# A change to a kernel

A Trainium2 kernel in raw Bass. Each change is traced through the code before it is run; then its result is given, and at the end why.

## The inputs

From the reference program:

~~~python
kernel_name = 'mk_xattn_ffn_d1_seqx_r4_953d0d'
~~~

The reference program's inputs, by name, type and shape:

~~~text
x: float32 [16, 256, 256]
fside_BxSxS_0: float32 [16, 256, 256]
ctx_1024: float32 [16, 256, 256]
L0_xattn_Wq: float32 [256, 256]
L0_xattn_bq: float32 [256]
L0_xattn_Wk: float32 [256, 256]
L0_xattn_bk: float32 [256]
L0_xattn_Wv: float32 [256, 256]
L0_xattn_bv: float32 [256]
L0_xattn_Wp: float32 [256, 256]
L0_xattn_bp: float32 [256]
L0_ffn_w_router: float32 [256, 8]
L0_ffn_w_gating: float32 [256, 8]
L0_ffn_w_gate: float32 [8, 256, 1024]
L0_ffn_w_up: float32 [8, 256, 1024]
L0_ffn_w_down: float32 [8, 1024, 256]
~~~

## The kernel

This version passes the check below. Parts that the changes do not touch are left out, as marked.

~~~python
from contextlib import ExitStack
import concourse.bass as bass
from concourse import mybir
ALU = mybir.AluOpType
ACT = mybir.ActivationFunctionType
AX = mybir.AxisListType
F32 = mybir.dt.float32
F32R = mybir.dt.float32r
F16 = mybir.dt.float16
BF16 = mybir.dt.bfloat16
P = 128
SLOTS = 4
# ... lines 13 to 15 left out
def kernel_body(nc, x, ctx1, ctx2, Wq, bq, Wk, bk, Wv, bv, Wp, bp, w_router, w_gating,
                              w_gate, w_up, w_down, out):
    B, N, D = x.shape
    E, _, F = w_gate.shape
    HD = 16
    H = D // HD
    QT = N // P
    KC = 4
# ... lines 24 to 30 stand in the diff
    HS = SLOTS * HD
    VW = 3 * HD + 1
    OCT = 8
    NOCT = STEPS // OCT
    DVE_LOW = (1, 3, 5, 7)
    SCALE = float(HD) ** -0.5
    T = B * N
    assert (N, D, H, B) == (256, 256, 16, 16) and F == 1024 and E == 8
    GB = 4
# ... lines 40 to 57 left out
    with ExitStack() as ctx:
        def sem(name):
            return ctx.enter_context(nc.semaphore(name))
        def sb(name, shape, dt=F32):
            return ctx.enter_context(nc.sbuf_tensor(name, shape, dt))
# ... lines 63 to 70 left out
        Pt = [sb(f"Pt{i}", [P, 2 * N]) for i in range(RING)]
        Pt_lo = [sb(f"Pt_lo{i}", [P, 2 * N], F16) for i in range(RING)]
        ident = sb("ident", [P, P])
        zeros = sb("zeros", [P, 4, 16])
        ident_r = sb("ident_r", [P, P], F32R)
# ... lines 76 to 87 left out
        XN = sb("XN", [P, QT, D])
        C1 = sb("C1", [P, QT, D])
        xT_hi, xT_lo = sb("xT_hi", [P, DC, N], F32R), sb("xT_lo", [P, DC, N], F32R)
        cT_hi, cT_lo = sb("cT_hi", [P, DC, N], F32R), sb("cT_lo", [P, DC, N], F32R)
        QK = sb("QK", [P, QT, D])
# ... lines 93 to 101 stand in the diff
        negmax = sb("negmax", [P, 2, 4])
        avs = sb("avs", [P, OCT, HD])
        rsum = sb("rsum", [P, OCT])
        ATT = sb("ATT", [P, QT, D])
        zT_hi, zT_lo = sb("zT_hi", [P, DC, N], F32R), sb("zT_lo", [P, DC, N], F32R)
# ... lines 107 to 122 left out
        cwT = sb("cwT", [E, N])
        ps_s = [pb(f"ps_s{i}", [P, NK]) for i in range(2)]
        ps_t = [pb(f"ps_t{i}", [P, 2 * N]) for i in range(2)]
        ps_a = pb("ps_a", [P, 512])
        ps_o = pb("ps_o", [P, DC, N])
        ps_m = [pb(f"ps_m{i}", [P, 512]) for i in range(2)]
        ps_gu = [ps_s[1], ps_t[1]]
# ... lines 130 to 133 left out
        xh, xl = sb("xh", [P, DC, GB, N], F32R), sb("xl", [P, DC, GB, N], F32R)
        acc = sb("acc", [P, DC, GB, N])
        hf = [sb(f"hf{i}", [P, N]) for i in range(FC)]
        h_hi = [sb(f"h_hi{i}", [P, N], F32R) for i in range(FC)]
        h_lo = [sb(f"h_lo{i}", [P, N], F32R) for i in range(FC)]
        cwb = sb("cwb", [P, GB, N])
        wout = sb("wout", [P, DC, N])
        yt = [sb(f"yt{i}", [P, QT, D]) for i in range(GB - 1)] + [X]
        class Count:
            def __init__(self, name, per):
                self.sem, self.per = sem(name), per
        fw_in = [Count(f"fw_in{n}", 16 * UPT) for n in range(3)]
        wh_done = Count("wh_done", 3 * UPT); wl_done = Count("wl_done", 3 * UPT)
        xhl_in = [Count(f"xhl_in{k}", 32) for k in range(GB)]
        cwb_in = [Count(f"cwb_in{k}", 16 * EPT) for k in range(GB)]
        CHUNKS = FC * STEPS
        gu_ps = Count("gu_ps", CHUNKS); tanh_done = Count("tanh_done", CHUNKS); gate_done = Count("gate_done", CHUNKS)
        hf_done = Count("hf_done", CHUNKS); hh_done = Count("hh_done", CHUNKS); hl_done = Count("hl_done", CHUNKS)
        d_ps = Count("d_ps", CHUNKS)
        wout_done = Count("wout_done", STEPS)
        acc_done = Count("acc_done", STEPS)
        acc_zero = sem("acc_zero"); y_ps = sem("y_ps"); y_done = sem("y_done")
        x1t_in = [sem(f"x1t_in{k}") for k in range(GB)]; y_out = [sem(f"y_out{k}") for k in range(GB)]
        w_in = sem("w_in"); const_ready = sem("const_ready"); w_split = sem("w_split")
        x_in = Count("x_in", 16); c1_in = Count("c1_in", 16); c2_in = Count("c2_in", 16)
        xr_in = Count("xr_in", 16)
        x1_out = Count("x1_out", 16); x2_out = Count("x2_out", 32); cw_out = Count("cw_out", 16)
        st_done = Count("st_done", 2); mv_done = Count("mv_done", 5); ve_done = Count("ve_done", 1)
        rstd_done = Count("rstd_done", 1); xn_done = Count("xn_done", 2)
        xT_ps = Count("xT_ps", 1); xT_h = Count("xT_h", 1); xT_l = Count("xT_l", 1)
        cT_ps = Count("cT_ps", 1); cT_h = Count("cT_h", 1); cT_l = Count("cT_l", 1)
        q_ps = Count("q_ps", 1); q_done = Count("q_done", 1)
# ... lines 166 to 176 stand in the diff
        avs_done = Count("avs_done", 4); rsum_done = Count("rsum_done", 4); att_done = Count("att_done", 4)
        aT_ps = Count("aT_ps", 1); aT_h = Count("aT_h", 1); aT_l = Count("aT_l", 1)
        o_ps = Count("o_ps", 1); x1_done = Count("x1_done", 1)
        st2_done = Count("st2_done", 2); mv2_done = Count("mv2_done", 5); ve2_done = Count("ve2_done", 1)
        rstd2_done = Count("rstd2_done", 1); x2_done = Count("x2_done", 2)
        x2T_ps = Count("x2T_ps", 1); x2T_h = Count("x2T_h", 1); x2T_l = Count("x2T_l", 1)
        lg_ps = Count("lg_ps", 1); lgs_done = Count("lgs_done", 1); lmax_done = Count("lmax_done", 1); ldif_done = Count("ldif_done", 1)
        lexp_done = Count("lexp_done", 2); lsum_done = Count("lsum_done", 1)
        cprod_done = Count("cprod_done", 1); csum_done = Count("csum_done", 2)
# ... lines 186 to 192 stand in the diff
                self.b, self.fixed = b, isinstance(b, int)
                self.low = b if self.fixed else low
                self.ffn, self.attn, self.last = self.low >= LAG, attn, self.fixed and b == LAG + TURNS - 1
            def has(self, d):
                return self.attn and (not self.fixed or 0 <= self.b + d < B)
            def wait(self, eng, count, d, nth):
                off = d * count.per + nth
                if self.fixed:
                    if self.b * count.per + off > 0:
                        eng.wait_ge(count.sem, self.b * count.per + off)
                else:
                    assert self.low * count.per + off > 0
                    eng.wait_ge(count.sem, self.b * count.per + off)
            def wait_ffn(self, eng, count, nth):
                self.wait(eng, count, -LAG, nth)
            def at(self, d):
                return bass.ds(self.b + d, 1)
        def turns(eng, body, first_weights=None, before_ffn=None, group_end=None):
# ... lines 211 to 224 left out
                body(Turn(b))
            if group_end:
                group_end(LAG + 2 * GB, False)
            with eng.Fori(LAG + 3 * GB, LAG + 4 * GB - 1) as b:
                body(Turn(b, LAG + 3 * GB, attn=False))
# ... lines 230 to 248 stand in the diff
            n, name, _, d = misc(turn, step - 1)
            return (n, name) if name in ("q", "o") else (None, None)
        def one_bank(turn, banks, i):
            return banks[0] if turn.ffn else banks[i % 2]
        def octet_bank(turn, o):
            return ps_a[:] if turn.ffn or o % 2 else ps_o[:].rearrange("p c n -> p (c n)")
        def output_bank(k):
            return ps_m[0][:] if k % 2 else ps_o[:].rearrange("p c n -> p (c n)")
        def wait_read_out(eng, turn, count, d, i):
            turn.wait(eng, count, d, i if turn.ffn else i - 1)
        def bank(n):
# ... lines 260 to 276 stand in the diff
            i = step + ahead
            return (i // STEPS, i % STEPS)
        V_AT = ((3, 5, 0), (0, 14, 1), (1, 22, 1), (2, 30, 1))
        def v_source(o):
            return VF[:, :, o * 4 * HD:(o + 1) * 4 * HD].rearrange("p c (h d) -> p c h d", d=HD)
        def v_rest():
            return vres[:].rearrange("p c (h d) -> p c h d", d=HD)
        def v_part(o, s):
            return VS[:, :, 4 * o:4 * o + 4, s * HD:(s + 1) * HD]
        def by_dve(i):
            return i % OCT in DVE_LOW
        def low_parts(i, dve):
            return sum(by_dve(j) == dve for j in range(i))
        def slots(stack, t, a, b, step):
            return stack[:, t * H:(t + QT) * H, a:b:step, :]
        def heads_twice(flat):
            v = flat.rearrange("p t (h d) -> p (t h) d", d=HD)
            return v.unsqueeze(2).broadcast_to([P, QT * H, 2, HD])
        def heads(flat):
            return flat.rearrange("p t (h d) -> p (t h) d", d=HD)
# ... lines 297 to 301 left out
        def _(eng):
            for n, w in enumerate((Wq, Wk, Wv, Wp)):
# ... lines 304 to 306 left out
            for n, v in enumerate((bq, bk, bv, bp)):
                eng.dma_start(braw[:, n], v.rearrange("(o n) -> o n", o=1).broadcast_to([2, D])).then_inc(w_in, 16)
            def one(v, turn, d):
                return v[turn.at(d)].rearrange("o p t d -> p (o t) d")
            def body(turn):
                for step in range(STEPS):
# ... lines 313 to 322 left out
                    if step == 8 and turn.has(1):
                        turn.wait(eng, v_3, 0, NOCT)
                        eng.dma_start(VF[:, QT:KC, :], one(c2_v, turn, 1)).then_inc(c2_in.sem, 16)
                    if step == 16 and turn.has(-1):
                        turn.wait(eng, x1_done, -1, 1)
                        eng.dma_start(x1_v[:, bass.ds((turn.b - 1) * QT, QT), :], X1[:]).then_inc(x1_out.sem, 16)
                    if step == 24 and turn.has(-1):
                        cols = bass.ds((turn.b - 1) * N, N)
                        turn.wait(eng, x2T_h, -1, 1)
                        eng.dma_start(d_xh[:, :, cols], zT_hi[:].bitcast(F32)).then_inc(x2_out.sem, 16)
                        turn.wait(eng, x2T_l, -1, 1)
                        eng.dma_start(d_xl[:, :, cols], zT_lo[:].bitcast(F32)).then_inc(x2_out.sem, 16)
                    if step == 31 and turn.has(-1):
                        turn.wait(eng, cwT_done, -1, 1)
                        eng.dma_start(d_cw[:, bass.ds((turn.b - 1) * N, N)], cwT[:]).then_inc(cw_out.sem, 16)
                    if turn.ffn:
                        ffn_loads(turn, step)
            def load_weights(n, e, quarter):
                ff = slice(quarter * UF, (quarter + 1) * UF)
# ... lines 342 to 345 left out
            def load_tokens(k, group):
                cols = bass.ds(group * (GB * N) + k * N, N)
                eng.dma_start(xh[:, :, k, :].bitcast(F32), d_xh[:, :, cols]).then_inc(xhl_in[k].sem, 16)
                eng.dma_start(xl[:, :, k, :].bitcast(F32), d_xl[:, :, cols]).then_inc(xhl_in[k].sem, 16)
            def load_combine(k, group, e):
                eng.dma_start(cwb[:, k, :], d_cw[bass.ds(e, 1), bass.ds(group * (GB * N) + k * N, N)]
                              .broadcast_to([P, N])).then_inc(cwb_in[k].sem, 16)
# ... lines 353 to 405 left out
            for count in (x1_out, x2_out, cw_out):
                eng.wait_ge(count.sem, count.per * B)
        @block.tensor
        def _(pe):
# ... lines 410 to 412 left out
            def project(ps, col, width, a, t, w, bias=None):
                if bias is not None:
                    pe.matmul(ps[:, col:col + width], minus_one[:], brow[:, bias].rearrange("p b n -> p (b n)"),
# ... lines 416 to 418 left out
                for act, wt in passes(a, w):
                    for c in range(DC):
                        mm = pe.matmul(ps[:, col:col + width], act[:, c, t * P:(t + 1) * P], wt[:, c, :],
                                       start=(n == 0), stop=(n == last))
                        n += 1
                return mm
            def transpose_in(ps, src):
                for c in range(DC):
                    for t in range(QT):
                        mm = pe.transpose(ps[:, c * N + t * P:c * N + (t + 1) * P],
                                          src[:, t, c * P:(c + 1) * P], ident[:])
                return mm
            def stack_block(stack, t, pair):
                return stack[:, t * H + 2 * pair:t * H + 2 * pair + 2].rearrange("p h s d -> p (h s d)")
            def do_misc(turn, n, name, k, d):
                ps = bank(n)
                wait_bank(pe, turn, n)
                if name == "xT":
                    turn.wait(pe, xn_done, 1, QT)
                    transpose_in(ps, XN).then_inc(xT_ps.sem, 1)
                elif name == "cT":
                    turn.wait(pe, c1_in, 1, 16)
                    transpose_in(ps, C1).then_inc(cT_ps.sem, 1)
                elif name == "q":
                    turn.wait(pe, xT_h, 1, 1)
                    turn.wait(pe, xT_l, 1, 1)
                    project(ps, 0, D, (xT_hi, xT_lo), 0, (wq_hi, wq_lo), slice(0, 1))
                elif name == "kv":
                    turn.wait(pe, cT_h, 1, 1)
                    turn.wait(pe, cT_l, 1, 1)
                    project(ps, 0, 2 * D, (cT_hi, cT_lo), k, (wkv_hi, wkv_lo),
                            slice(1, 3)).then_inc(kv_ps.sem, 1)
                elif name == "kT":
                    if k == 0:
                        for count in (ks_h, ks_l, ms_h, ms_l):
                            turn.wait(pe, count, 1, 1)
                    for t in range(KC):
# ... lines 456 to 477 stand in the diff
                elif name == "o":
                    turn.wait(pe, aT_h, -1, 1)
                    turn.wait(pe, aT_l, -1, 1)
                    project(ps, 0, D, (zT_hi, zT_lo), 0, (wp_hi, wp_lo), slice(3, 4))
                elif name == "x2T":
                    turn.wait(pe, x2_done, -1, QT)
                    transpose_in(ps, XN).then_inc(x2T_ps.sem, 1)
                elif name == "lg":
                    turn.wait(pe, x2T_h, -1, 1)
                    turn.wait(pe, x2T_l, -1, 1)
                    for t in range(QT):
                        col = t * 4 * E
                        for c in range(DC):
                            pe.matmul(ps[:, col:col + 4 * E], zT_hi[:, c, t * P:(t + 1) * P],
                                      wr[:, c].rearrange("p s e -> p (s e)"), start=(c == 0), stop=False)
                        for c in range(DC):
                            mm = pe.matmul(ps[:, col:col + 2 * E], zT_lo[:, c, t * P:(t + 1) * P], wr[:, c, 0, :],
                                           start=False, stop=(c == DC - 1))
                    mm.then_inc(lg_ps.sem, 1)
                elif name == "cwT":
                    turn.wait(pe, cw_done, -1, 1)
                    for t in range(QT):
                        mm = pe.transpose(ps[0:E, t * P:(t + 1) * P], cw[:, t, :], ident[:])
                    mm.then_inc(cwT_ps.sem, 1)
            def finish_misc(n, name):
                a, w, bias, count = {"q": ((xT_hi, xT_lo), (wq_hi, wq_lo), slice(0, 1), q_ps),
                                     "o": ((zT_hi, zT_lo), (wp_hi, wp_lo), slice(3, 4), o_ps)}[name]
                project(bank(n), D, D, a, 1, w, bias).then_inc(count.sem, 1)
            def gate_up(k, w, q):
                ff = slice(q * P, (q + 1) * P)
                for col, name in ((0, "g"), (N, "u")):
                    n = 0
                    for tok, wt in passes((xh, xl), w[name]):
                        for c in range(DC):
                            mm = pe.matmul(ps_gu[q][:, col:col + N], wt[:, c, ff], tok[:, c, k, :],
                                           start=(n == 0), stop=(n == 3 * DC - 1))
                            n += 1
                mm.then_inc(gu_ps.sem, 1)
# ... lines 516 to 526 left out
            def down(turn, step, q):
# ... lines 528 to 533 left out
                for c in range(DC):
                    for n, (hid, wt) in enumerate(passes((h_hi[q], h_lo[q]), W[unit % 2]["d"])):
                        mm = pe.matmul(ps_o[:, c, :], wt[:, q, c * P:(c + 1) * P], hid[:],
                                       start=(q == 0 and c == 0 and n == 0),
                                       stop=(q == FC - 1 and c == DC - 1 and n == 2))
                mm.then_inc(d_ps.sem, 1)
            def before_ffn():
                pe.wait_ge(max_done.sem, LAG * STEPS + AHEAD)
                pe.wait_ge(exp_done.sem, LAG * STEPS)
                for count in (avs_done, rsum_done):
                    pe.wait_ge(count.sem, LAG * NOCT - 1)
# ... lines 545 to 548 left out
            def group_end(first, last):
                pe.wait_ge(wout_done.sem, (first - LAG) * STEPS + (GB * STEPS + 1))
                wait_bank(pe, Turn(first + GB, LAG + GB), 0)
                for k in range(GB):
# ... lines 553 to 555 left out
                    for t in range(QT):
                        for c in range(DC):
                            mm = pe.transpose(output_bank(k)[:, t * D + c * P:t * D + (c + 1) * P], acc[:, c, k, t * P:(t + 1) * P], ident[:])
                    mm.then_inc(y_ps, 1)
                pe.wait_ge(y_done, first - (LAG - GB))
            pe.wait_ge(const_ready, CONSTS)
            pe.wait_ge(w_split, W_PARTS)
            def body(turn):
                for step in range(STEPS):
# ... lines 565 to 569 left out
                    n, name = second_half(turn, step)
                    if name:
                        finish_misc(n, name)
                    d, i = item_at(step, AHEAD)
                    if turn.has(d):
# ... lines 575 to 585 stand in the diff
                        down(turn, step, 1)
# ... lines 587 to 604 stand in the diff
                            mm = pe.matmul(a, Pt_lo[slot][:, col:col + P], VS[:, kc, h, :],
                                           start=False, stop=(kc == KC - 1))
# ... lines 607 to 622 stand in the diff
            def tanh_of(q):
                act.activation(hf[q][:], ps_gu[q][:, 0:N], ACT.Tanh, scale=0.5).then_inc(tanh_done.sem, 1)
            def high_of(q):
                act.activation(h_hi[q][:], hf[q][:], ACT.Copy).then_inc(hh_done.sem, 1)
            def weights_high(w, n):
                act.activation(w["gud"[n]][0][:], raw_weights(n), ACT.Copy).then_inc(wh_done.sem, 1)
# ... lines 629 to 654 left out
            def body(turn):
                for step in range(STEPS):
                    tanh_ahead(turn, step, 0)
                    n, name, k, d = misc(turn, step)
                    ps = bank(n) if name else None
                    if name in ("xT", "cT", "aT", "x2T"):
                        d, full, hi, out_c, used = {
                            "xT": (1, xT_ps, xT_hi, xT_h, (q_ps, 1)),
                            "cT": (1, cT_ps, cT_hi, cT_h, (kv_ps, QT)),
                            "aT": (-1, aT_ps, zT_hi, aT_h, (o_ps, 1)),
                            "x2T": (-1, x2T_ps, zT_hi, x2T_h, (lg_ps, 1))}[name]
                        if name == "x2T":
# ... lines 667 to 669 left out
                        if name == "aT":
                            turn.wait(act, lg_ps, -2, 1)
                            turn.wait(act, x2_out, -2, 32)
                        act.activation(hi[:].rearrange("p c n -> p (c n)"), ps[:], ACT.Copy).then_inc(out_c.sem, 1)
                    if name == "kT":
# ... lines 675 to 714 stand in the diff
                            if o == 0:
                                turn.wait(act, v_done, d, QT)
                                turn.wait(act, c2_in, d, 16)
                            turn.wait(act, av_ps, d - 1, OCT * (o + 1))
                            act.activation(v_part(o, 0), v_source(o), ACT.Copy).then_inc(v_1.sem, 1)
                        if step == at + 1 and turn.has(d):
                            turn.wait(act, v_r, d, o + 1)
                            act.activation(v_part(o, 1), v_rest(), ACT.Copy).then_inc(v_2.sem, 1)
                    if step == 26 and turn.has(-1):
                        turn.wait(act, ldif_done, -1, 1)
                        turn.wait(act, cprod_done, -2, 1)
                        turn.wait(act, lsum_done, -2, 1)
                        for g, scale in enumerate((1.0, GATE_SCALE)):
                            act.activation(lexp[:, :, g, :], ldif[:, :, g, :], ACT.Exp,
                                           scale=scale).then_inc(lexp_done.sem, 1)
# ... lines 730 to 736 stand in the diff
                    high_ahead(turn, step, 1)
# ... lines 738 to 744 stand in the diff
        def _(dve):
            dve.wait_ge(w_in, 16 * 10)
            dve.tensor_copy(bhi[:], braw[:]).then_inc(w_split, 1)
            parts = [(wq_hi[:], wq_lo[:], wraw[:, 0]), (wkv_hi[:, :, 0:D], wkv_lo[:, :, 0:D], wraw[:, 1]),
                     (wkv_hi[:, :, D:2 * D], wkv_lo[:, :, D:2 * D], wraw[:, 2]),
                     (wp_hi[:], wp_lo[:], wraw[:, 3]), (wr[:, :, 0, :], wr[:, :, 1, :], rraw[:])]
            for hi, _, raw in parts:
                dve.tensor_copy(hi, raw).then_inc(w_split, 1)
            for n, (hi, lo, raw) in enumerate(parts):
                dve.wait_ge(w_split, 2 + n)
                dve.tensor_tensor(lo, raw, hi.bitcast(F32), ALU.subtract).then_inc(w_split, 1)
            dve.wait_ge(const_ready, 8)
# ... lines 757 to 763 stand in the diff
                dve.scalar_tensor_tensor(out=hf[q][:], in0=hf[q][:], scalar=1.0, in1=ps_gu[q][:, 0:N],
                                         op0=ALU.add, op1=ALU.mult).then_inc(gate_done.sem, 1)
            def hidden_of(q):
                dve.tensor_tensor(hf[q][:], hf[q][:], ps_gu[q][:, N:2 * N], ALU.mult).then_inc(hf_done.sem, 1)
            def low_of(q):
                dve.tensor_tensor(h_lo[q][:], hf[q][:], h_hi[q][:].bitcast(F32), ALU.subtract).then_inc(hl_done.sem, 1)
            def ahead(turn, step, q, wait_for, work):
# ... lines 771 to 773 left out
            def weigh_output(turn, step):
                if turn.ffn:
# ... lines 776 to 779 left out
                    dve.scalar_tensor_tensor(out=wout[:], in0=ps_o[:], scalar=0.5,
                                             in1=cwb[:, k, :].unsqueeze(1).broadcast_to([P, DC, N]),
# ... lines 782 to 797 left out
            def norm_stats(turn, d, at, step, src, src_in, stt, m, v, st_c, mv_c, ve_c, rs_c):
                if step == at:
# ... lines 800 to 803 left out
                if step == at + 1:
# ... lines 805 to 807 left out
                if step == at + 2:
# ... lines 809 to 813 left out
                if step == at + 3:
# ... lines 815 to 844 left out
            def body(turn):
                for step in range(STEPS):
                    ahead(turn, step, 0, tanh_done, gate_of)
                    if turn.has(-1):
                        norm_stats(turn, -1, 15, step, X1, x1_done, st2, mv2, ve2, st2_done, mv2_done, ve2_done, rstd2_done)
# ... lines 850 to 853 left out
                    if turn.has(d) and i % OCT == OCT - 1:
                        o = i // OCT
                        a = octet_bank(turn, o)[:, 0:OCT * VW].rearrange("p (i w) -> p i w", w=VW)
                        turn.wait(dve, av_ps, d, i + 1)
                        turn.wait(dve, att_done, d, o)
                        dve.tensor_reduce(avs[:], a[:, :, 0:3 * HD].rearrange("p i (s d) -> p i d s", d=HD),
                                          AX.X, ALU.add).then_inc(avs_done.sem, 1)
                        dve.reciprocal(rsum[:], a[:, :, 3 * HD]).then_inc(rsum_done.sem, 1)
                    d, i = item_at(step, -BEHIND - 2)
                    if turn.has(d) and i % OCT == OCT - 1:
# ... lines 864 to 868 left out
                        dve.tensor_tensor(
                            ATT[:, :, o * 4 * HD:(o + 1) * 4 * HD].rearrange("p t (h d) -> p h t d", d=HD),
                            avs[:].rearrange("p (h t) d -> p h t d", t=QT),
                            rsum[:].rearrange("p (h t) -> p h t", t=QT).unsqueeze(3).broadcast_to([P, OCT // QT, QT, HD]),
                            ALU.mult).then_inc(att_done.sem, 1)
                    ahead(turn, step, 0, gate_done, hidden_of)
                    d, i = item_at(step, AHEAD)
                    if turn.has(d):
                        turn.wait(dve, s_ps, d, i + 1)
                        if i % 4 == 0:
                            turn.wait(dve, mq_l, d, i // 4 - 1)
                        dve.tensor_reduce(negmax[:, (i // 4) % 2, i % 4:i % 4 + 1], one_bank(turn, ps_s, i)[:], AX.X, ALU.max,
                                          negate=True).then_inc(max_done.sem, 1)
                    ahead(turn, step, 1, tanh_done, gate_of)
                    d, i = item_at(step, -1)
                    if turn.has(d) and by_dve(i):
                        turn.wait(dve, exp_done, d, i + 1)
                        slot = i % RING
                        dve.tensor_tensor(Pt_lo[slot][:], Pt[slot][:], Pt[slot][:].bitcast(BF16)[:, 1::2],
                                          ALU.subtract).then_inc(lo_dve.sem, 1)
                    ahead(turn, step, 1, gate_done, hidden_of)
                    ahead(turn, step, 0, hh_done, low_of)
                    n, name, k, d = misc(turn, step)
                    ps = bank(n) if name else None
                    if name in ("xT", "cT", "aT", "x2T"):
                        d, hi, lo, hi_c, lo_c, used = {
                            "xT": (1, xT_hi, xT_lo, xT_h, xT_l, (q_ps, 1)),
                            "cT": (1, cT_hi, cT_lo, cT_h, cT_l, (kv_ps, QT)),
                            "aT": (-1, zT_hi, zT_lo, aT_h, aT_l, (o_ps, 1)),
                            "x2T": (-1, zT_hi, zT_lo, x2T_h, x2T_l, (lg_ps, 1))}[name]
                        turn.wait(dve, hi_c, d, 1)
                        turn.wait(dve, used[0], d - 1, used[1])
                        dve.tensor_tensor(lo[:].rearrange("p c n -> p (c n)"), ps[:],
# ... lines 902 to 904 left out
                    if name2 == "o":
                        turn.wait(dve, o_ps, -1, 1)
                        turn.wait(dve, xr_in, -1, 16)
                        dve.tensor_tensor(X1[:], bank(n2)[:].rearrange("p (t n) -> p t n", n=D), X1[:],
                                          ALU.add).then_inc(x1_done.sem, 1)
# ... lines 910 to 916 left out
                    if name == "lg":
                        parts = ps[:, 0:QT * 4 * E].rearrange("p (t s e) -> p t s e", t=QT, s=2)
                        lg = lgs[:].rearrange("p t (g e) -> p t g e", g=2)
# ... lines 920 to 922 left out
                        dve.tensor_reduce(lmax[:], lg, AX.X, ALU.max).then_inc(lmax_done.sem, 1)
                        turn.wait(dve, lmax_done, -1, 1)
                        turn.wait(dve, lexp_done, -2, 2)
                        dve.tensor_tensor(ldif[:], lg, lmax[:].unsqueeze(3).broadcast_to([P, QT, 2, E]),
                                          ALU.subtract).then_inc(ldif_done.sem, 1)
# ... lines 928 to 934 left out
                    ahead(turn, step, 1, hh_done, low_of)
            turns(dve, body, None, before_ffn, group_end)
        @block.gpsimd
        def _(pool):
            pool.memset(ident[:], 0.0).then_inc(const_ready, 1)
            pool.memset(neg_half[:], -0.5).then_inc(const_ready, 1)
# ... lines 941 to 948 stand in the diff
            def take_off(turn, d, o, s, src, part_done, res, res_done):
                turn.wait(pool, part_done, d, o + 1)
                pool.tensor_tensor(res, src, v_part(o, s), ALU.subtract).then_inc(res_done.sem, 1)
            def weights_low(w, n):
# ... lines 953 to 965 left out
            def zero_acc(first, transposed):
                zero = zeros[:, 0:1, 0:1].broadcast_to([P, DC, N])
# ... lines 968 to 982 left out
            pool.wait_ge(const_ready, CONSTS)
            def body(turn):
                for step in range(STEPS):
                    d, i = item_at(step, AHEAD - 1)
                    if turn.has(d) and i % 4 == 3:
                        pair = i // 4
                        cols = mq[pair % 2][:].rearrange("p t (h r) -> p h t r", r=HS)
# ... lines 990 to 1000 stand in the diff
                        turn.wait(pool, x2_done, -2, QT)
                        pool.tensor_tensor(rstd2[:], ve2[:], neg_half[:], ALU.pow).then_inc(rstd2_done.sem, 1)
                    if step == 26 and turn.has(2):
                        turn.wait(pool, ve_done, 2, 1)
# ... lines 1005 to 1007 left out
                    if turn.has(d) and not by_dve(i):
                        turn.wait(pool, exp_done, d, i + 1)
                        slot = i % RING
                        pool.tensor_tensor(Pt_lo[slot][:], Pt[slot][:], Pt[slot][:].bitcast(BF16)[:, 1::2],
                                           ALU.subtract).then_inc(lo_pool.sem, 1)
                    for o, at, d in V_AT:
                        if step == at and turn.has(d):
                            turn.wait(pool, v_3, d, o)
# ... lines 1016 to 1024 stand in the diff
                        turn.wait(pool, ks_h, 1, 1)
                        pool.tensor_tensor(slots(kstack, 0, 1, 2, 1)[:, :, 0, :], heads(QK[:]),
                                           slots(kstack, 0, 0, 1, 1)[:, :, 0, :].bitcast(F32),
                                           ALU.subtract).then_inc(ks_l.sem, 1)
                    if step == 13 and turn.has(1):
                        turn.wait(pool, ms_h, 1, 1)
                        pool.tensor_tensor(slots(kstack, QT, 1, 2, 1)[:, :, 0, :], heads(VF[:, QT:KC, :]),
                                           slots(kstack, QT, 0, 1, 1)[:, :, 0, :].bitcast(F32),
# ... lines 1033 to 1040 left out
def kernel(**inputs):
# ... lines 1042 to 1051 left out
    for i, (shape, dtype) in enumerate(_OUTS):
# ... lines 1053 to 1058 left out
~~~

## The check

Each version is built for the chip and then run in the instruction-level simulator with its race detector on. The run must end, and the outputs must be finite and agree with the reference within bounds. A version can fail by a data race, a semaphore race, a deadlock, NaN or inf, wrong values, a read of memory that it has not written, or a refusal by the build. The simulator fills memory that was never written with NaN and refuses most reads of bytes that still belong to an earlier tile.

## Change 1, to the kernel above

~~~diff
--- before.py
+++ after.py
@@ -24,7 +24,8 @@
     NK = KC * P
     DC = D // P
     STEPS = H * QT
-    AHEAD = 12
+    AHEAD = 8
+    QRING = 4
     BEHIND = 5
     RING = 8
     PAIRS = H // 2
@@ -93,9 +94,8 @@
         VF = sb("VF", [P, KC, D])
         qstack = sb("qstack", [P, QT * H, SLOTS, HD], F32R)
         kstack = sb("kstack", [P, KC * H, SLOTS, HD], F32R)
-        QTs = sb("QTs", [P, PAIRS, N], F32R)
+        QTs = sb("QTs", [P, QRING, 2, N], F32R)
         mq = [sb(f"mq{i}", [P, QT, P], F32R) for i in range(2)]
-        QMs = [sb(f"QMs{i}", [P, N], F32R) for i in range(2)]
         KTs = sb("KTs", [P, PAIRS, NK], F32R)
         VS = sb("VS", [P, KC, H, VW], BF16)
         vres = sb("vres", [P, KC, 4 * HD])
@@ -166,11 +166,11 @@
         kv_ps = Count("kv_ps", 2); k_done = Count("k_done", 2); v_done = Count("v_done", 2)
         qs_h = Count("qs_h", 1); qs_l = Count("qs_l", 1)
         ks_h = Count("ks_h", 1); ks_l = Count("ks_l", 1); ms_h = Count("ms_h", 1); ms_l = Count("ms_l", 1)
-        qT_ps = Count("qT_ps", 4); qT_done = Count("qT_done", 4)
+        qT_ps = Count("qT_ps", 8); qT_done = Count("qT_done", 16)
         kT_ps = Count("kT_ps", 8); kT_done = Count("kT_done", 8)
         v_1 = Count("v_1", 4); v_r = Count("v_r", 4); v_2 = Count("v_2", 4); v_3 = Count("v_3", 4)
         s_ps = Count("s_ps", 32); max_done = Count("max_done", 32)
-        mq_h = Count("mq_h", 8); mq_l = Count("mq_l", 8); qm_ps = Count("qm_ps", 8); qm_done = Count("qm_done", 8)
+        mq_h = Count("mq_h", 8); mq_l = Count("mq_l", 8); qm_ps = Count("qm_ps", 8); qm_done = Count("qm_done", 16)
         t_ps = Count("t_ps", 32); exp_done = Count("exp_done", 32)
         lo_dve = Count("lo_dve", STEPS // OCT * len(DVE_LOW)); lo_pool = Count("lo_pool", STEPS - lo_dve.per)
         av_ps = Count("av_ps", 32)
@@ -186,7 +186,7 @@
         cden_done = Count("cden_done", 1); crec_done = Count("crec_done", 1); cw_done = Count("cw_done", 1)
         cwT_ps = Count("cwT_ps", 1); cwT_done = Count("cwT_done", 1)
         LOOP_FROM = 2
-        CONSTS = 12
+        CONSTS = 13
         W_PARTS = 12
         class Turn:
             def __init__(self, b, low=None, attn=True):
@@ -230,19 +230,24 @@
             body(Turn(LAG + 4 * GB - 1, attn=False))
             if group_end:
                 group_end(LAG + 3 * GB, True)
-        MISC = [(0, "qm", 1, 0, qm_done, 2), (1, "xT", 0, 1, xT_l, 1), (2, "kT", 7, 0, kT_done, 8),
-                (3, "cT", 0, 1, cT_l, 1), (4, "qm", 2, 0, qm_done, 3), (5, "qT", 3, 0, qT_done, 4),
-                (6, "q", 0, 1, q_done, 1), (8, "qm", 3, 0, qm_done, 4), (9, "aT", 0, -1, aT_l, 1),
-                (10, "kv", 0, 1, v_done, 1), (11, "kv", 1, 1, v_done, 2), (12, "qm", 4, 0, qm_done, 5),
-                (13, "o", 0, -1, x1_done, 1), (15, "qT", 0, 1, qT_done, 1), (16, "qm", 5, 0, qm_done, 6),
-                (17, "kT", 0, 1, kT_done, 1), (18, "kT", 1, 1, kT_done, 2), (19, "kT", 2, 1, kT_done, 3),
-                (20, "qm", 6, 0, qm_done, 7), (21, "kT", 3, 1, kT_done, 4), (22, "qT", 1, 1, qT_done, 2),
-                (23, "x2T", 0, -1, x2T_l, 1), (24, "qm", 7, 0, qm_done, 8), (25, "lg", 0, -1, ldif_done, 1),
-                (26, "kT", 4, 1, kT_done, 5), (27, "qT", 2, 1, qT_done, 3), (28, "qm", 0, 1, qm_done, 1),
-                (29, "kT", 5, 1, kT_done, 6), (30, "kT", 6, 1, kT_done, 7), (31, "cwT", 0, -1, cwT_done, 1)]
+        MISC = [(0, "kT", 5, 0), (1, "kT", 6, 0), (2, "qq", 1, 0), (3, "cT", 0, 1), (4, "kT", 7, 0), (6, "qq", 2, 0),
+                (8, "aT", 0, -1), (9, "kv", 0, 1), (10, "qq", 3, 0), (11, "kv", 1, 1), (12, "o", 0, -1),
+                (14, "qq", 4, 0), (15, "xT", 0, 1), (16, "q", 0, 1), (18, "qq", 5, 0), (19, "kT", 0, 1),
+                (20, "kT", 1, 1), (21, "kT", 2, 1), (22, "qq", 6, 0), (23, "x2T", 0, -1), (24, "kT", 3, 1),
+                (25, "lg", 0, -1), (26, "qq", 7, 0), (27, "kT", 4, 1), (30, "qq", 0, 1), (31, "cwT", 0, -1)]
+        def q_ahead(k, d):
+            return (k + 2) % PAIRS, d + (k + 2) // PAIRS
+        def released(name, k, d):
+            if name == "qq":
+                ahead, da = q_ahead(k, d)
+                return [(d, qm_done, 2 * k + 2), (da, qT_done, 2 * ahead + 2)]
+            count, nth = {"kT": (kT_done, k + 1), "kv": (v_done, k + 1), "xT": (xT_l, 1), "cT": (cT_l, 1), "aT": (aT_l, 1),
+                          "x2T": (x2T_l, 1), "q": (q_done, 1), "o": (x1_done, 1), "lg": (ldif_done, 1),
+                          "cwT": (cwT_done, 1)}[name]
+            return [(d, count, nth)]
         def misc(turn, step):
-            for n, (s, name, k, d, _, _) in enumerate(MISC):
-                if s == step and turn.has(d):
+            for n, (s, name, k, d) in enumerate(MISC):
+                if s == step and any(turn.has(at) for at, _, _ in released(name, k, d)):
                     return n, name, k, d
             return None, None, None, None
         def second_half(turn, step):
@@ -260,17 +265,12 @@
             return ps_m[n % 2]
         def wait_bank(eng, turn, n):
             m = n - 2
-            while m >= 0:
-                _, _, _, d, count, nth = MISC[m]
-                if turn.has(d):
-                    turn.wait(eng, count, d, nth)
-                    return
-                m -= 2
-            m += len(MISC)
-            while m >= 0:
-                _, _, _, d, count, nth = MISC[m]
-                if turn.has(d - 1):
-                    turn.wait(eng, count, d - 1, nth)
+            while m >= -len(MISC):
+                freed = [(d - (m < 0), count, nth) for d, count, nth in released(*MISC[m % len(MISC)][1:])]
+                for d, count, nth in freed:
+                    if turn.has(d):
+                        turn.wait(eng, count, d, nth)
+                if any(turn.has(d) for d, _, _ in freed):
                     return
                 m -= 2
         def item_at(step, ahead):
@@ -456,22 +456,21 @@
                         mm = pe.transpose(ps[:, t * P:(t + 1) * P].bitcast(F32R), stack_block(kstack, t, k),
                                           ident_r[:])
                     mm.then_inc(kT_ps.sem, 1)
-                elif name == "qm":
-                    pe.matmul(ps[:, 0:N], ident_r[:], QTs[:, k, :], start=True, stop=False)
-                    turn.wait(pe, mq_l, d, k + 1)
-                    for t in range(QT):
-                        mm = pe.matmul(ps[:, t * P:(t + 1) * P], mq[k % 2][:, t, :], ident_r[:],
-                                       start=False, stop=(t == QT - 1))
-                    mm.then_inc(qm_ps.sem, 1)
-                elif name == "qT":
-                    if k == 0:
-                        turn.wait(pe, qs_h, 1, 1)
-                        turn.wait(pe, qs_l, 1, 1)
-                    for pr in range(2):
+                elif name == "qq":
+                    if turn.has(d):
+                        turn.wait(pe, mq_l, d, k + 1)
                         for t in range(QT):
-                            mm = pe.transpose(ps[:, pr * N + t * P:pr * N + (t + 1) * P].bitcast(F32R),
-                                              stack_block(qstack, t, 2 * k + pr), ident_r[:])
-                    mm.then_inc(qT_ps.sem, 1)
+                            mm = pe.transpose(ps[:, t * P:(t + 1) * P].bitcast(F32R), mq[k % 2][:, t, :], ident_r[:])
+                        mm.then_inc(qm_ps.sem, 1)
+                    pair, da = q_ahead(k, d)
+                    if turn.has(da):
+                        if pair == 0:
+                            turn.wait(pe, qs_h, da, 1)
+                            turn.wait(pe, qs_l, da, 1)
+                        for t in range(QT):
+                            mm = pe.transpose(ps[:, N + t * P:N + (t + 1) * P].bitcast(F32R),
+                                              stack_block(qstack, t, pair), ident_r[:])
+                        mm.then_inc(qT_ps.sem, 1)
                 elif name == "aT":
                     turn.wait(pe, att_done, -1, NOCT)
                     transpose_in(ps, ATT).then_inc(aT_ps.sem, 1)
@@ -575,11 +574,10 @@
                         h, qt = i // QT, i % QT
                         if i % 4 == 0:
                             turn.wait(pe, kT_done, d, h // 2 + 1)
-                            turn.wait(pe, qT_done, d, h // 4 + 1)
+                            turn.wait(pe, qT_done, d, 2 * (h // 2) + 2)
                         wait_read_out(pe, turn, max_done, d, i)
-                        r = slice(HS * (h % 2), HS * (h % 2) + HS)
-                        pe.matmul(one_bank(turn, ps_s, i)[:], QTs[r, h // 2, qt * P:(qt + 1) * P], KTs[r, h // 2, :],
-                                  start=True, stop=True).then_inc(s_ps.sem, 1)
+                        pe.matmul(one_bank(turn, ps_s, i)[:], QTs[:, h // 2 % QRING, h % 2, qt * P:(qt + 1) * P],
+                                  KTs[:, h // 2, :], start=True, stop=True).then_inc(s_ps.sem, 1)
                     if turn.ffn:
                         gate_up_ahead(turn, step, 1)
                         down(turn, step, 0)
@@ -587,18 +585,17 @@
                     d, i = item_at(step, -BEHIND)
                     if turn.has(d):
                         h, qt, o = i // QT, i % QT, i // OCT
-                        if qt == 0:
-                            if by_dve(i) or by_dve(i + 1):
-                                turn.wait(pe, lo_dve, d, low_parts(i + 2, True))
-                            turn.wait(pe, lo_pool, d, low_parts(i + 2, False))
+                        if i % 4 == 0:
+                            turn.wait(pe, lo_dve, d, low_parts(i + 4, True))
+                            turn.wait(pe, lo_pool, d, low_parts(i + 4, False))
                         if i % OCT == 0:
                             turn.wait(pe, v_3, d, o + 1)
                             for count in (avs_done, rsum_done):
                                 turn.wait(pe, count, d, o if turn.ffn else o - 1)
                         a = octet_bank(turn, o)[:, (i % OCT) * VW:(i % OCT + 1) * VW]
                         for kc in range(KC):
-                            slot = (2 * h + kc // 2) % RING
-                            col = (kc % 2) * N + qt * P
+                            slot = (i // 4 * KC + kc) % RING
+                            col = (h % 2) * N + qt * P
                             hi = Pt[slot][:].bitcast(BF16)
                             pe.matmul(a, hi[:, 2 * col + 1:2 * (col + P):2], VS[:, kc, h, :],
                                       start=(kc == 0), stop=False)
@@ -607,16 +604,13 @@
                         mm.then_inc(av_ps.sem, 1)
                     if turn.has(0):
                         i = step
-                        h, half = i // 2, i % 2
-                        if i % 4 == 0:
-                            turn.wait(pe, qm_done, 0, h // 2 + 1)
+                        pair, kc = i // KC, i % KC
+                        if kc == 0:
+                            turn.wait(pe, qm_done, 0, 2 * pair + 2)
                         wait_read_out(pe, turn, exp_done, 0, i)
-                        r = slice(HS * (h % 2), HS * (h % 2) + HS)
-                        for c in range(2):
-                            kc = 2 * half + c
-                            mm = pe.matmul(one_bank(turn, ps_t, i)[:, c * N:(c + 1) * N], KTs[r, h // 2, kc * P:(kc + 1) * P],
-                                           QMs[(h // 2) % 2][r, :], start=True, stop=True)
-                        mm.then_inc(t_ps.sem, 1)
+                        pe.matmul(one_bank(turn, ps_t, i)[:], KTs[:, pair, kc * P:(kc + 1) * P],
+                                  QTs[:, pair % QRING].rearrange("p h n -> p (h n)"),
+                                  start=True, stop=True).then_inc(t_ps.sem, 1)
             turns(pe, body, None, before_ffn, group_end)
         @block.scalar
         def _(act):
@@ -675,40 +669,44 @@
                         turn.wait(act, kT_ps, d, k + 1)
                         turn.wait(act, t_ps, d - 1, 4 * k + 4)
                         act.activation(KTs[:, k, :], ps[:], ACT.Copy).then_inc(kT_done.sem, 1)
-                    if name == "qm":
-                        turn.wait(act, qm_ps, d, k + 1)
-                        turn.wait(act, t_ps, d, 4 * k - 4)
-                        act.activation(QMs[k % 2][:], ps[:, 0:N], ACT.Copy).then_inc(qm_done.sem, 1)
+                    if name == "qq":
+                        if turn.has(d):
+                            turn.wait(act, qm_ps, d, k + 1)
+                            for h in range(2):
+                                top = slice(HS * h + 2 * HD, HS * h + 2 * HD + 2)
+                                act.activation(QTs[top, k % QRING, h, :], ps[top, 0:N], ACT.Copy).then_inc(qm_done.sem, 1)
+                        pair, da = q_ahead(k, d)
+                        if turn.has(da):
+                            turn.wait(act, qT_ps, da, pair + 1)
+                            turn.wait(act, t_ps, da, KC * (pair - QRING + 1))
+                            for h in range(2):
+                                r = slice(HS * h, HS * h + HS)
+                                act.activation(QTs[r, pair % QRING, h, :], ps[r, N:2 * N], ACT.Copy).then_inc(qT_done.sem, 1)
                     if name == "kv":
                         turn.wait(act, kv_ps, 1, k + 1)
                         if k == 0:
-                            turn.wait(act, qs_l, 1, 1)
+                            turn.wait(act, qs_l, 0, 1)
                             turn.wait(act, v_3, 0, NOCT)
                         act.activation(QK[:, k, :], ps[:, 0:D], ACT.Copy).then_inc(k_done.sem, 1)
                         act.activation(VF[:, k, :], ps[:, D:2 * D], ACT.Copy).then_inc(v_done.sem, 1)
-                    if name == "qT":
-                        turn.wait(act, qT_ps, d, k + 1)
-                        turn.wait(act, qm_ps, d - 1, 2 * k + 2)
-                        act.activation(QTs[:, 2 * k:2 * k + 2, :].rearrange("p r n -> p (r n)"), ps[:],
-                                       ACT.Copy).then_inc(qT_done.sem, 1)
                     if name == "cwT":
                         turn.wait(act, cwT_ps, -1, 1)
                         turn.wait(act, cw_out, -2, 16)
                         act.activation(cwT[:], ps[0:E, 0:N], ACT.Copy).then_inc(cwT_done.sem, 1)
                     weights_ahead(turn, step)
                     tanh_ahead(turn, step, 1)
-                    if step == 8 and turn.has(1):
+                    if step == 19 and turn.has(1):
                         turn.wait(act, q_done, 1, 1)
-                        turn.wait(act, qT_ps, 0, PAIRS // 2)
+                        turn.wait(act, qT_ps, 0, PAIRS)
                         act.activation(slots(qstack, 0, 0, 2, 1), heads_twice(QK[:]), ACT.Copy).then_inc(qs_h.sem, 1)
                     if step == 12 and turn.has(1):
                         turn.wait(act, k_done, 1, QT)
                         turn.wait(act, kT_ps, 0, PAIRS)
-                        act.activation(slots(kstack, 0, 0, 3, 2), heads_twice(QK[:]), ACT.Copy).then_inc(ks_h.sem, 1)
+                        act.activation(slots(kstack, 0, 0, 4, 3), heads_twice(QK[:]), ACT.Copy).then_inc(ks_h.sem, 1)
                     if step == 13 and turn.has(1):
                         turn.wait(act, c2_in, 1, 16)
                         turn.wait(act, kT_ps, 0, PAIRS)
-                        act.activation(slots(kstack, QT, 0, 3, 2), heads_twice(VF[:, QT:KC, :]),
+                        act.activation(slots(kstack, QT, 0, 4, 3), heads_twice(VF[:, QT:KC, :]),
                                        ACT.Copy).then_inc(ms_h.sem, 1)
                     for o, at, d in V_AT:
                         if step == at and turn.has(d):
@@ -730,7 +728,7 @@
                     n, name = second_half(turn, step)
                     if name == "q":
                         turn.wait(act, q_ps, 1, 1)
-                        turn.wait(act, ks_l, 0, 1)
+                        turn.wait(act, ks_l, 1, 1)
                         act.activation(QK[:].rearrange("p t n -> p (t n)"), bank(n)[:], ACT.Copy,
                                        scale=SCALE).then_inc(q_done.sem, 1)
                     high_ahead(turn, step, 0)
@@ -738,7 +736,7 @@
                     if turn.has(0):
                         i = step
                         turn.wait(act, t_ps, 0, i + 1)
-                        turn.wait(act, av_ps, 0, (i - RING) // 2 * 2 + 2)
+                        turn.wait(act, av_ps, 0, KC * (i // KC) - RING + KC)
                         act.activation(Pt[i % RING][:], one_bank(turn, ps_t, i)[:], ACT.Exp).then_inc(exp_done.sem, 1)
             turns(act, body, first_weights, before_ffn)
         @block.vector
@@ -757,7 +755,8 @@
             dve.scalar_tensor_tensor(out=brow[:], in0=bhi[:].bitcast(F32), scalar=ident[0:2, 1:2], in1=braw[:],
                                      op0=ALU.mult, op1=ALU.subtract).then_inc(w_split, 1)
             dve.tensor_copy(ident_r[:], ident[:]).then_inc(const_ready, 1)
-            dve.memset(qstack[:, :, 3, :].bitcast(F32), 0.0).then_inc(const_ready, 1)
+            dve.memset(qstack[:, :, 2, :].bitcast(F32), 0.0).then_inc(const_ready, 1)
+            dve.memset(QTs[:].bitcast(F32), 0.0).then_inc(const_ready, 1)
             for m in mq:
                 dve.memset(m[:].bitcast(F32), 0.0).then_inc(const_ready, 1)
             def gate_of(q):
@@ -941,8 +940,8 @@
             pool.memset(zeros[:], 0.0).then_inc(const_ready, 1)
             pool.memset(minus_one[:].bitcast(F32), -1.0).then_inc(const_ready, 1)
             pool.memset(VS[:, :, :, 3 * HD:VW], 1.0).then_inc(const_ready, 1)
-            pool.memset(kstack[:, :, 3, 2:HD].bitcast(F32), 0.0).then_inc(const_ready, 1)
-            pool.memset(kstack[:, :, 3, 0:2].bitcast(F32), 1.0).then_inc(const_ready, 1)
+            pool.memset(kstack[:, :, 2, 2:HD].bitcast(F32), 0.0).then_inc(const_ready, 1)
+            pool.memset(kstack[:, :, 2, 0:2].bitcast(F32), 1.0).then_inc(const_ready, 1)
             pool.wait_ge(const_ready, 1)
             pool.affine_select(out=ident[:], in_=ident[:], compare_op=ALU.not_equal, fill=1.0, base=0,
                                pattern=[[-1, P]], channel_multiplier=1).then_inc(const_ready, 1)
@@ -990,11 +989,11 @@
                         nm = negmax[:, pair % 2, :].rearrange("p (h t) -> p h t", t=QT)
                         turn.wait(pool, max_done, d, i + 1)
                         turn.wait(pool, qm_ps, d, pair - 1)
-                        pool.tensor_tensor(cols[:, :, :, 3 * HD], nm,
+                        pool.tensor_tensor(cols[:, :, :, 2 * HD], nm,
                                            zeros[:, 0, 0:4].rearrange("p (h t) -> p h t", t=QT),
                                            ALU.add).then_inc(mq_h.sem, 1)
                         turn.wait(pool, mq_h, d, pair + 1)
-                        pool.tensor_tensor(cols[:, :, :, 3 * HD + 1], nm, cols[:, :, :, 3 * HD].bitcast(F32),
+                        pool.tensor_tensor(cols[:, :, :, 2 * HD + 1], nm, cols[:, :, :, 2 * HD].bitcast(F32),
                                            ALU.subtract).then_inc(mq_l.sem, 1)
                     if step == 18 and turn.has(-1):
                         turn.wait(pool, ve2_done, -1, 1)
@@ -1016,9 +1015,9 @@
                             take_off(turn, d, o, 0, v_source(o), v_1, v_rest(), v_r)
                         if step == at + 1 and turn.has(d):
                             take_off(turn, d, o, 1, v_rest(), v_2, v_part(o, 2), v_3)
-                    if step == 9 and turn.has(1):
+                    if step == 20 and turn.has(1):
                         turn.wait(pool, qs_h, 1, 1)
-                        pool.tensor_tensor(slots(qstack, 0, 2, 3, 1)[:, :, 0, :], heads(QK[:]),
+                        pool.tensor_tensor(slots(qstack, 0, 3, 4, 1)[:, :, 0, :], heads(QK[:]),
                                            slots(qstack, 0, 0, 1, 1)[:, :, 0, :].bitcast(F32),
                                            ALU.subtract).then_inc(qs_l.sem, 1)
                     if step == 12 and turn.has(1):
~~~

### Trace

1. The hunks in order.
- AHEAD goes 12 to 8 and QRING=4 is new.
- QTs becomes [P,4,2,N] and QMs is dropped.
- qT_ps goes to 8 a turn; qT_done and qm_done go to 16.
- CONSTS goes to 13.
- MISC is retimed, with "qq" replacing "qm" and "qT". q_ahead and released are new, and misc and wait_bank are rewritten.
- PE: "qq" transposes mq into columns 0:N and qstack into N:2N of one ps_m bank. The score, AV and t matmuls are re-indexed.
- ACT: "qq" copies are new. qs_h moves to step 19, kstack copies go to slots 0 and 3, and the QK and Pt waits change.
- DVE memsets qstack slot 2 and QTs. Pool memsets kstack slot 2, mq columns move to 2*HD, and qs_l moves to step 20 with slot 3.

2. Constants. Pool adds 8 to const_ready by its affine_select. DVE adds ident_r, qstack, QTs and two mq, which is 5. The total of 13 equals CONSTS. PE waits for CONSTS, and ACT writes QTs only after qT_ps from PE, so the memset precedes the copies. QTs is 4*2*256*4 = 8192 bytes, as before, and QMs frees 2048.

3. Do the slots still pair correctly? q holds hi, hi, max, lo. k holds hi, lo, ones, hi, since `slots(kstack, 0, 0, 4, 3)` picks 0 and 3 and Pool fills 1. The products are hi*hi, hi*lo and lo*hi, with max times 1 on two rows. The max rows are HS*h+32 and +33, so ACT starts at partitions 32 and 96, which is mq column 2*HD. The qT copy restores zeros on those rows before each pair's scores, and the other head's rows stay at the memset zero. The values are right.

4. Is the t product laid out as AV reads it? ps_t is [key, (h n)], 512 fp32, one bank. Exp item i lands in slot i%8 = (4*pair+kc)%8. AV reads slot (i//4*4+kc)%8 at column (h%2)*N+qt*P. These agree. AV at i%4==0 waits for low parts through i+4, so all four key chunks are present: item 0 at step 5 needs exp of item 3 (step 3) and its low part (step 4).

5. Pt reuse. ACT waits for av_ps at 4*pair-8+4. For pair 2 that is 4, the four AV items of pair 0, the last user of those slots. For item 8 the fourth AV is issued at step 8 at the latest, before t in the PE body, so no cycle forms. For pair 7 it is 24, which covers pair 5.

6. QTs ring. "qq" k writes pair k+2 and waits for t_ps at 4*(pair-3).
- Pair 3 at step 2 waits for 0, meaning the whole previous turn.
- Pair 7 at step 18 waits for 16, issued by step 15.
- Pair 0 of the next turn at step 22 waits for 32-12=20, issued by step 19.

Scores for pair p begin at step 4p-8. Pair 3 begins at 4 after its copy at 2, and next pair 0 begins at 24 after 22. Max rows are written after s_ps, max_done, mq_l and qm_ps, so the pair's scores have read the zeros.

7. mq timing. Pool makes pair p at step 4p-4: pair 1 at 0, pair 7 at 24, next pair 0 at 28. The "qq" steps are 2, 26 and 30. The pool wait `qm_ps, d, pair - 1` releases the mq slot of pair-2. t for pair p waits for qm_done 2p+2, two increments a pair.

8. QK and qstack. kv at 9 and 11 writes k, and kstack is built at 12. q finishes at 17 after `ks_l, 1, 1`; qs_h at 19 waits for qT_ps 8, whose last increment is at step 18; qs_l follows at 20. PE pair 0 at 22 waits for both. The next kv waits for `qs_l, 0, 1`. This closes.

9. Moved work. xT at 15 reads XN. x2 goes to XN only after ve2 at step 18, and DVE has by then passed xT_h in step 15. The exact x2 wait is in left-out lines. kT 7 at step 4 precedes kstack at 12 and scores of pair 7 at 20. aT at 8 follows the attention result at step 6.

10. wait_bank. MISC has 26 entries, an even number, so bank parity survives the wrap. For n=0, m=-2 is qq 0, released by qm_done 2 and qT_done 6 of the current index. Both copies are awaited before the next entry writes that bank, so reuse between entries is closed.

11. Inside one "qq" entry, what orders PE's second half against ACT's first read? PE issues `transpose(ps[:, t * P:(t + 1) * P]...)` twice, then `mm.then_inc(qm_ps.sem, 1)`. It goes straight on to `transpose(ps[:, N + t * P:...]` in the same 2 KiB bank. ACT does `turn.wait(act, qm_ps, d, k + 1)` and at once reads `ps[top, 0:N]`; only afterwards does it wait for qT_ps.

12. Could another wait close that gap? For pair != 0, PE's second part has no wait at all. For pair 0 it waits for qs_h and qs_l, neither of which follows the qm read. qm_done is awaited by PE only at t or at a later wait_bank, after the second transposes. ACT's earlier waits in the step do not cover them either.

13. Does it matter with disjoint columns? The Trainium skill, in "PSUM — Partial Sum Buffer", says a TensorE write and a ScalarE read in one bank and 32-partition quadrant collide even at different columns. The transposes write all 128 partitions, and ACT reads partitions 32:34 and 96:98, so quadrants 1 and 3 are shared. Columns 0:256 and 256:512 of fp32 are one 2 KiB bank.

14. When is it met first? At b=-1, steps 22 and 26 perform only the qT half. Step 30, qq 0 with d=1, has both: mq of pair 0, then qstack of pair 2 with no wait between. ACT may start on the qm_ps increment while PE writes two more blocks. The other printed misc entries increment only after the last write of their bank, so this exposure is new.

15. Weighing. Layout, ring and counts close on printed lines. The one open place is the shared bank in "qq", where PE writes and ACT reads unordered from the first entry with both halves. It gives no wrong order of values and no deadlock, so the forecast is a race report for a PSUM bank conflict. The remaining doubt is whether the detector treats disjoint columns of a bank as conflicting.

Verdict before the run: it fails with a data race (chance of passing: 24 in 100).

### Result

The version failed with a data race.

~~~text
PsumBankConflict: PSUM bank conflict (core 0): Activation READ(ps_m0) and the earlier PE WRITE(ps_m0) both use PSUM bank 6, partitions 32-63, and nothing orders them: the earlier instruction is PE instruction #70 and engine Activation is only synchronized with PE instructions through #68.
Prior Instruction I-1572 :  PE Matmult out=[dt.float32r@ps_m0_set+384:[[512, 128], [1, 128]]] in=[dt.float32r@ident_r_set:[[128, 128], [1, 128]], dt.float32r@qstack_set+1280:[[2048, 128], [1, 128]]] start_tensor_calc=True stop_tensor_calc=True is_transpose=True tile_size=(128, 128) tile_position=(0, 0)  update:S[qT_ps]++1
Current Instruction I-16143 : ACT Activation wait:S[qm_ps]>=1 out=[dt.float32r@QTs_set+65536:[[2048, 2], [1, 256]]] in=[dt.float32@ps_m0_set+16384:[[512, 2], [1, 256]], 0, 1, 0] func=ActivationFunctionType.Copy  update:S[qm_done]++1
~~~

## Trying a fix

Steps 11 to 14 found it: the ACT copy waiting for `qm_ps` >= 1 reads `ps_m0`, while PE #70, the second pair-2 block of qq 0 at offset 384, is unordered. ACT must wait for `qT_ps` before either copy whenever the entry has both halves.

~~~diff
--- before.py
+++ after.py
@@ -671,4 +671,7 @@
                         act.activation(KTs[:, k, :], ps[:], ACT.Copy).then_inc(kT_done.sem, 1)
                     if name == "qq":
+                        pair, da = q_ahead(k, d)
+                        if turn.has(da):
+                            turn.wait(act, qT_ps, da, pair + 1)
                         if turn.has(d):
                             turn.wait(act, qm_ps, d, k + 1)
@@ -676,7 +679,5 @@
                                 top = slice(HS * h + 2 * HD, HS * h + 2 * HD + 2)
                                 act.activation(QTs[top, k % QRING, h, :], ps[top, 0:N], ACT.Copy).then_inc(qm_done.sem, 1)
-                        pair, da = q_ahead(k, d)
                         if turn.has(da):
-                            turn.wait(act, qT_ps, da, pair + 1)
                             turn.wait(act, t_ps, da, KC * (pair - QRING + 1))
                             for h in range(2):
~~~

`qT_ps` follows the last PE write of the bank, so both ACT reads come after it, and `wait_bank` already guards the next write. PE needs neither ACT copy to issue its second half; for pair 0 it needs `qs_h` and `qs_l` from steps 19 and 20, before step 22. No count changes and no cycle forms. The remaining risk is a fault hidden behind the first report, chiefly around moved steps whose partners stand in left-out lines. Chance of passing: 83 in 100.

The patched version passed the check.

The run confirms that ordering both `ACT` reads behind `qT_ps` clears the report and that no second fault shows in the check; the patched version was not run on a chip. The patch cures the fault and keeps the packed bank. It gives up the overlap of the first `ACT` copies with PE's `qstack` transposes. Issuing the `qstack` half before the `mq` half on PE is another place to mend, untried.

## Why change 1 failed

The rule that decides the case is in the Trainium skill's "PSUM — Partial Sum Buffer": a TensorE write and a ScalarE read of one bank and 32-partition quadrant must be ordered, even at different columns. Before the change, "qm" and "qT" were separate entries. Each signalled after its last write to its bank, and `wait_bank` held the bank's next entry until the copy was done.

A chip would be harmed too: where the accesses overlap in time, the skill gives `PSUM_COLLISION`, status 1004 and mostly wrong data for the reader. That was not run here.

The trace in hindsight. The forecast was right. Steps 11 to 13 decided it, and step 14 named the exact entry, which the message confirms.

The result settles the doubt in step 15: disjoint columns of one bank and quadrant do conflict for the detector. Step 9 left the `x2` wait to left-out lines; the patched version shows no fault there in the check.

To carry over. When two PE products with separate semaphores are packed into one PSUM bank, check that the read of the first half and PE's write of the second are ordered, either by the reader waiting for that write or by PE waiting for the read, since disjoint columns in a shared 32-partition quadrant can still collide.
